# A change to a kernel

A Trainium2 kernel in raw Bass. Each change is traced through the code before it is run; then its result is given, and at the end why.

## The inputs

The reference program's inputs, by name, type and shape:

~~~text
x: float32 [32, 64, 128]
ctx_1024: float32 [32, 64, 128]
fside_BxSx3_0: float32 [32, 64, 3]
L0_attn_gain: float32 []
L0_attn_w_q: float32 [128, 128]
L0_attn_w_k: float32 [128, 128]
L0_attn_w_v: float32 [128, 128]
L0_attn_w_o: float32 [128, 128]
L0_xattn_Wq: float32 [128, 128]
L0_xattn_bq: float32 [128]
L0_xattn_Wk: float32 [128, 128]
L0_xattn_bk: float32 [128]
L0_xattn_Wv: float32 [128, 128]
L0_xattn_bv: float32 [128]
L0_xattn_Wo: float32 [128, 128]
L0_xattn_bo: float32 [128]
L0_ffn_w_gate: int32 [384, 128]
L0_ffn_w_up: int32 [384, 128]
L0_ffn_w_down: int32 [128, 384]
L1_attn_w_q: float32 [128, 128]
L1_attn_s_q: float32 []
L1_attn_b_q: float32 [128]
L1_attn_w_k: float32 [128, 128]
L1_attn_s_k: float32 []
L1_attn_b_k: float32 [128]
L1_attn_w_v: float32 [128, 128]
L1_attn_s_v: float32 []
L1_attn_b_v: float32 [128]
L1_attn_w_o: float32 [128, 128]
L1_attn_s_o: float32 []
L1_attn_b_o: float32 [128]
L1_xattn_Wq: float32 [128, 128]
L1_xattn_bq: float32 [128]
L1_xattn_Wk: float32 [128, 128]
L1_xattn_bk: float32 [128]
L1_xattn_Wv: float32 [128, 128]
L1_xattn_bv: float32 [128]
L1_xattn_Wo: float32 [128, 128]
L1_xattn_bo: float32 [128]
L1_xattn_P: float32 [16, 16]
L1_ffn_w_gate: float32 [384, 128]
L1_ffn_w_up: float32 [384, 128]
L1_ffn_w_down: float32 [128, 384]
L2_attn_w_attn: float32 [128, 384]
L2_attn_w_proj: float32 [128, 128]
L2_xattn_ln_m_g: float32 [128]
L2_xattn_ln_m_b: float32 [128]
L2_xattn_ln_l_g: float32 [128]
L2_xattn_ln_l_b: float32 [128]
L2_xattn_Wq: float32 [128, 1024]
L2_xattn_Wkv: float32 [128, 2048]
L2_xattn_Wout: float32 [1024, 128]
L2_ffn_base_w: float32 [128, 128]
L2_ffn_base_b: float32 [128]
L2_ffn_lora_A: float32 [8, 128, 16]
L2_ffn_lora_B: float32 [8, 16, 128]
L2_ffn_router_w: float32 [8, 128]
L2_ffn_router_b: float32 [8]
L3_attn_Wq: float32 [128, 128]
L3_attn_Wk: float32 [128, 128]
L3_attn_Wv: float32 [128, 128]
L3_attn_conv_q: float32 [128, 4]
L3_attn_conv_k: float32 [128, 4]
L3_attn_conv_v: float32 [128, 4]
L3_attn_Wb: float32 [128, 4]
L3_attn_fir_s: float32 [128, 3]
L3_attn_fir_m: float32 [128, 15]
L3_attn_fir_l: float32 [128, 64]
L3_attn_gW1: float32 [2688, 256]
L3_attn_gb1: float32 [256]
L3_attn_gW2: float32 [256, 20]
L3_attn_gb2: float32 [20]
L3_attn_log_tau: float32 [4]
L3_attn_eps_logit: float32 [4, 5]
L3_attn_norm_w: float32 [32]
L3_attn_Wo: float32 [128, 128]
L3_xattn_Wq: float32 [128, 128]
L3_xattn_bq: float32 [128]
L3_xattn_Wk: float32 [128, 128]
L3_xattn_bk: float32 [128]
L3_xattn_Wv: float32 [128, 128]
L3_xattn_bv: float32 [128]
L3_xattn_Wo: float32 [128, 128]
L3_xattn_bo: float32 [128]
L3_ffn_router_w: float32 [128, 8]
L3_ffn_w1: float32 [8, 128, 128]
L3_ffn_w2: float32 [8, 128, 128]
L3_ffn_shared_gate_up: float32 [128, 256]
L3_ffn_shared_down: float32 [128, 128]
L3_ffn_shared_gate_w: float32 [128, 1]
~~~

## The kernel

This version passes the check below. Parts that the changes do not touch are left out, as marked.

~~~python
from contextlib import ExitStack
import numpy as np
import concourse.bass as bass
from concourse import mybir
ALU = mybir.AluOpType
ACT = mybir.ActivationFunctionType
AX = mybir.AxisListType.X
F32 = mybir.dt.float32
I32 = mybir.dt.int32
P = 128
SEQ = 64
B = 32
# ... lines 13 to 15 left out
TS = 2
ST = TS * P
# ... lines 18 to 31 left out
def constants():
# ... lines 33 to 35 left out
    c["ident"] = (i == j)
# ... lines 37 to 67 left out
    at, n = {}, 0
    for name, w in widths:
        at[name] = (n, w)
# ... lines 71 to 98 left out
    def up(self, name=None):
        self.n += 1
        if name:
            self.also(name)
        return self.sem, 1
# ... lines 104 to 106 left out
    def at(self, name, stream=None):
        return self.sem, self.known[(*self.label, (stream or self.stream).round, name)] if self.known else 1
# ... lines 109 to 131 left out
def decoder(nc, x, ctx_in, coords, const_d, aw_d, raw_d, intw_d, cw_d, stat_d, fd_d, out, known):
    es = ExitStack()
    with es:
# ... lines 135 to 138 left out
        X = sb("X", [P, NT, P])
# ... lines 140 to 156 left out
        T, A, V, G, S = nc.tensor, nc.scalar, nc.vector, nc.gpsimd, nc.sync
# ... lines 158 to 163 left out
        for s, st in enumerate(streams):
# ... lines 165 to 197 left out
        ident = cc("ident")
# ... lines 199 to 243 left out
        def vector_prologue():
# ... lines 245 to 253 left out
            V.tensor_reduce(s9[:, :], w9, AX, ALU.max, apply_absolute_value=True).then_inc(*v.up())
# ... lines 255 to 257 left out
            V.tensor_reduce(SM[:, 0:4], sq4, AX, ALU.add).then_inc(*v.up("l0a.sums"))
# ... lines 259 to 328 left out
        def tensor_prologue():
# ... lines 330 to 332 left out
            for k in range(4):
                if k >= 2:
                    T.wait_ge(*a.at(f"ctx.columns{k - 2}"))
                for j in range(4):
                    m = T.transpose(PS[k % 2][:, 0, j * P:(j + 1) * P], ctok[:, 4 * k + j, :], ident)
# ... lines 338 to 340 left out
            for w in range(9):
                m = T.transpose(PS[1][:, 1 + w // 4, (w % 4) * P:(w % 4 + 1) * P], q9t[:, w, :], ident)
            m.then_inc(*p.up("l1f.weights_t"))
            T.wait_ge(*v.at("l0a.weights"))
            for w in range(4):
                m = T.transpose(PS[0][:, 1, w * P:(w + 1) * P], sq4[:, w, :], ident)
            m.then_inc(*p.up("l0a.weights_t"))
            T.wait_ge(*a.at("ctx.normed"))
            for k in range(4, 8):
                T.wait_ge(*a.at(f"ctx.columns{k - 2}"))
                for j in range(4):
                    m = T.transpose(PS[k % 2][:, 0, j * P:(j + 1) * P], cnt[:, 4 * (k - 4) + j, :], ident)
                m.then_inc(*p.up(f"ctx.columns{k}"))
        def scalar_prologue():
# ... lines 355 to 357 left out
            for k in range(4):
                A.wait_ge(*p.at(f"ctx.columns{k}"))
                A.copy(CT[:, 4 * k * P:4 * (k + 1) * P], PS[k % 2][:, 0, :]).then_inc(*a.up(f"ctx.columns{k}"))
# ... lines 361 to 365 left out
            for k in range(3):
                n = min(4, 9 - 4 * k)
                A.copy(L1F[:, 4 * k:4 * k + n, :],
                       PS[1][:, 1 + k, 0:n * P].rearrange("p (w d) -> p w d", d=P)).then_inc(*a.up())
            A.wait_ge(*p.at("l0a.weights_t"))
            A.copy(L0A[:, :, :], PS[0][:, 1, :].rearrange("p (w d) -> p w d", d=P)).then_inc(*a.up())
            for k in range(4, 8):
                A.wait_ge(*p.at(f"ctx.columns{k}"))
                A.copy(CN[:, 4 * (k - 4) * P:4 * (k - 3) * P], PS[k % 2][:, 0, :]).then_inc(*a.up(f"ctx.columns{k}"))
# ... lines 375 to 401 left out
        def pool_norm(st, k, factor=1.0, eps=1e-5):
# ... lines 403 to 412 left out
        def keep_clock(st, bank, first, second):
            for _ in range(second if st.s else first):
                T.matmul(st.ps[:, bank, 0:ST], lhsT=ident, rhs=CC[:, 0:ST], start=True, stop=True)
        def tensor_norm(st, k, early=()):
# ... lines 417 to 424 left out
            for j in range(TS):
                m = T.transpose(st.ps[:, 0, j * P:(j + 1) * P], st.xn[:, j, :], ident)
            m.then_inc(*st.pe.up(f"{k}.xt"))
            yield
        def scalar_norm(st, k, early=()):
# ... lines 430 to 433 left out
            A.copy(st.xt[:, :], st.ps[:, 0, 0:ST]).then_inc(*st.act.up(f"{k}.xt"))
            yield
        def tensor_values(st, k, src, weight, bank):
# ... lines 437 to 441 left out
            m.then_inc(*st.pe.up(f"{k}.values"))
        def scalar_values(st, k, bank):
            A.wait_ge(*st.pe.at(f"{k}.values"))
            for g in range(2):
                rows = slice(64 * g, 64 * g + 64)
                A.copy(st.vo[rows, :, g, :, 0:HD],
                       st.ps[rows, bank, 0:SQ * SEQ].rearrange("p (n h d) -> p n h d", h=2, d=HD)).then_inc(
                    *st.act.up(f"{k}.values{g}"))
        def vector_softmax(st, k, width, E):
            v = st.dve
            for r in range(GR):
# ... lines 453 to 458 left out
                V.tensor_reduce(mx, sc3, AX, ALU.max).then_inc(*v.up())
# ... lines 460 to 464 left out
        def scalar_softmax(st, k, parts, scale):
            def kept(u, r):
                A.wait_ge(*u.pe.at(f"{k}.turned{r}"))
                A.copy(parts(u)[1][:, 512 * r:512 * r + 512], u.ps[:, r, :]).then_inc(*u.act.up(f"{k}.turned{r}"))
            E = parts(st)[0]
# ... lines 470 to 480 left out
        def tensor_softmax(st, k, parts, weigh, lag):
            E = parts(st)[0]
            for r in range(GR):
                yield
                T.wait_ge(*st.act.at(f"{k}.exps{r}"))
                for n in range(4):
                    m = T.transpose(st.ps[:, r, n * P:(n + 1) * P], E[:, (4 * r + n) * P:(4 * r + n + 1) * P], ident)
# ... lines 488 to 532 left out
        def tensor_features(st, k):
            yield
            T.wait_ge(*st.dve.at(f"{k}.weighed"))
            for j in range(TS):
                m = T.transpose(st.ps[:, 1, j * P:(j + 1) * P], st.on[:, j, :], ident)
# ... lines 538 to 551 left out
        def tensor_attention(st, k, w, src, mix=False, rope=False):
# ... lines 553 to 607 left out
        def scalar_attention(st, k, w, masks=None, mix=None, rope=False, scale_v=1.0, own=False):
# ... lines 609 to 650 left out
        def vector_attention(st, k, w, masks=None, mix=None, rope=None, scale_o=1.0):
# ... lines 652 to 677 left out
                    V.wait_ge(*v.now())
                    V.tensor_tensor(rq[:, 0, :, :], rq[:, 0, :, :], rq[:, 1, :, :], ALU.add).then_inc(
                        *v.up(f"{k}.rotated"))
                    yield
                    V.wait_ge(*v.now())
                    for n, (dst, mask) in enumerate(((qm, "parity"), (km, "pair"))):
                        V.tensor_scalar(dst[:, :, 0, :], rq[:, 0, n, :].rearrange("p (q t) -> p q t", q=SQ),
                                        cc(mask)[:, 0:1], None, ALU.mult).then_inc(*v.up(f"{k}.operands" if n else None))
                else:
                    for h in range(2):
                        o = masks + 2 * h
                        V.tensor_scalar(qm[:, :, h, :], ps[:, 0, 0:ST].rearrange("p (q t) -> p q t", q=SQ),
                                        MASKS[:, o:o + 1], MASKS[:, o + 1:o + 2], ALU.mult, ALU.add).then_inc(
                            *v.up(f"{k}.operands" if h else None))
            yield
            yield from vector_softmax(st, k, SEQ, E)
            yield from vector_weigh(st, k, None)
            yield
            yield
            V.wait_ge(*st.pool.at(f"{k}.xb"))
            yield from vector_project(st, k, scale_o, st.xb[:, :, :])
            yield
        def pool_attention(st, k, w):
            yield from pool_norm(st, k)
            G.wait_ge(*st.dve.at(f"{k}.xn1"))
            G.tensor_tensor(st.xb[:, :, :], st.x[:, :, :], bc(w(f"{k}_bo"), 1, TS), ALU.add).then_inc(
                *st.pool.up(f"{k}.xb"))
            for _ in range(5):
                yield
        def tensor_l0_attention(st):
            k, ps, ar = "L0a", st.ps, st.ar
            w = L0A[:, :, :].rearrange("p w d -> p (w d)")
            qf = ar[:, 0:512].rearrange("p (j n) -> p j n", j=TS)
            vt, mm = ar[:, 1024:1024 + ST], ar[:, 2048:2560]
            g4 = ar[:, 1536:2048].rearrange("p (a b n) -> p a b n", a=2, b=2)
            yield from tensor_norm(st, k)
            T.wait_ge(*st.act.at(f"{k}.xt"))
            for j in range(TS):
                T.matmul(ps[:, j, 0:2 * P], lhsT=st.xt[:, j * P:(j + 1) * P], rhs=w[:, 0:2 * P], start=True, stop=True)
            T.matmul(ps[:, 2, 0:ST], lhsT=w[:, 2 * P:3 * P], rhs=st.xt[:, :], start=True, stop=True).then_inc(
                *st.pe.up(f"{k}.qkv"))
            yield
            yield
            keep_clock(st, 3, 3, 3)
            yield
            T.wait_ge(*st.dve.at(f"{k}.qk"))
            for q in range(SQ):
                rows = slice(SEQ * (q % 2), SEQ * (q % 2) + SEQ)
                m = T.matmul(ps[:, q % 2, (q // 2) * P:(q // 2 + 1) * P], lhsT=qf[rows, q // 2, 0:P],
# ... lines 727 to 732 stand in the diff
            for q in range(SQ):
                m = T.matmul(ps[:, 3, q * P:(q + 1) * P], lhsT=g4[:, q % 2, q // 2, :], rhs=w[:, 3 * P:4 * P],
                             start=True, stop=True)
            m.then_inc(*st.pe.up(f"{k}.mixed"))
            yield
            T.wait_ge(*st.act.at(f"{k}.mixed"))
            for q in range(SQ):
                rows = slice(SEQ * (q % 2), SEQ * (q % 2) + SEQ)
                m = T.matmul(ps[rows, 3, (q // 2) * P:(q // 2 + 1) * P], lhsT=vt[:, q * SEQ:(q + 1) * SEQ],
                             rhs=mm[:, q * P:(q + 1) * P], start=True, stop=True)
            m.then_inc(*st.pe.up(f"{k}.out"))
            yield
        def scalar_l0_attention(st):
            k, ps, ar, a = "L0a", st.ps, st.ar, st.act
            sq = ar[:, 512:1024].rearrange("p (j n d) -> p j n d", j=TS, d=HD)
            pq = ps[:, 0:TS, 0:2 * P].rearrange("p j (n d) -> p j n d", d=HD)
            g4 = ar[:, 1536:2048].rearrange("p (a b n) -> p a b n", a=2, b=2)
# ... lines 750 to 756 stand in the diff
            A.activation(g4, g4, ACT.Exp, scale=0.125).then_inc(*a.up(f"{k}.exps"))
            yield
            A.wait_ge(*st.pe.at(f"{k}.mixed"))
            A.copy(ar[:, 2048:2560], ps[:, 3, :]).then_inc(*a.up(f"{k}.mixed"))
            yield
            yield
        def vector_rsqrt(v, y, x_, tmp):
            yi, xi = y.bitcast(I32), x_.bitcast(I32)
            yield
            V.wait_ge(*v.now())
            V.tensor_scalar(yi, xi, 1, None, ALU.logical_shift_right).then_inc(*v.up())
            yield
            V.wait_ge(*v.now())
            V.tensor_scalar(yi, yi, -1, 0x5f3759df, ALU.mult, ALU.add).then_inc(*v.up())
            for _ in range(3):
                yield
                V.wait_ge(*v.now())
                V.tensor_tensor(tmp, y, x_, ALU.mult).then_inc(*v.up())
                yield
                V.wait_ge(*v.now())
                V.scalar_tensor_tensor(tmp, tmp, -0.5, y, ALU.mult, ALU.mult).then_inc(*v.up())
                yield
                V.wait_ge(*v.now())
                V.scalar_tensor_tensor(y, tmp, 1.5, y, ALU.add, ALU.mult).then_inc(*v.up())
            yield
        def vector_l0_attention(st):
            k, ps, ar, v = "L0a", st.ps, st.ar, st.dve
            qk = ar[:, 0:512].rearrange("p (j n d) -> p j n d", j=TS, d=HD)
            sq = ar[:, 512:1024].rearrange("p (j n d) -> p j n d", j=TS, d=HD)
            pq = ps[:, 0:TS, 0:2 * P].rearrange("p j (n d) -> p j n d", d=HD)
            ss = st.sc[:, 64:128].rearrange("p (j n) -> p j n", j=TS)
            g4 = ar[:, 1536:2048].rearrange("p (a b n) -> p a b n", a=2, b=2)
            mx = st.sc[:, 128:132].rearrange("p (a b) -> p a b", a=2)
            yield from vector_norm(st, k)
            yield
            V.wait_ge(*st.act.at(f"{k}.squares"))
            V.tensor_reduce(ss, sq, AX, ALU.add).then_inc(*v.up())
            yield
            yield from vector_rsqrt(v, st.sc[:, 256:320], st.sc[:, 64:128], st.sc[:, 320:384])
            V.wait_ge(*v.now())
            V.tensor_tensor(st.sc[:, 64:128], st.sc[:, 64:128], st.sc[:, 256:320], ALU.mult).then_inc(*v.up())
            yield
            V.wait_ge(*v.now())
            V.tensor_scalar(ss, ss, float(1 / np.sqrt(HD)), 1e-4, ALU.mult, ALU.add).then_inc(*v.up())
            yield
            V.wait_ge(*v.now())
            V.reciprocal(ss, ss).then_inc(*v.up())
            yield
            V.wait_ge(*v.now())
# ... lines 806 to 812 left out
            V.tensor_reduce(mx, g4, AX, ALU.max).then_inc(*v.up())
# ... lines 814 to 818 left out
            V.tensor_reduce(mx, g4, AX, ALU.add).then_inc(*v.up())
# ... lines 820 to 892 left out
        def scalar_part_a(st):
            for i in range(NITER):
# ... lines 895 to 902 left out
                A.copy(XT[:, st.cols], st.ps[:, 0, 0:ST]).then_inc(*st.act.up("L1f.xt"))
                yield
        def vector_part_a(st):
            v = st.dve
            for i in range(NITER):
# ... lines 908 to 915 left out
                V.tensor_reduce(st.sc[:, 4:5], XT[:, st.cols], AX, ALU.max, apply_absolute_value=True).then_inc(*v.up())
# ... lines 917 to 938 left out
        bank = [PS[n // 4][:, n % 4, :] for n in range(8)]
# ... lines 940 to 949 left out
        def scalar_cross_weights(name, first):
# ... lines 951 to 953 left out
            for b in range(2):
                for g in range(2):
                    A.copy(heads[:, b, g, :, :], bank[3 + 2 * g + b].rearrange("p (c d) -> p c d", d=P)).then_inc(
                        *main.act.up(f"{name}.kept" if b and g else None))
        def tensor_scales(name, most):
            p, v, n = main.pe, main.dve, most.shape[1]
            T.wait_ge(*v.at(f"{name}.most"))
            for j in range(n):
                m = T.transpose(bank[7][0:1, j * P:(j + 1) * P], most[:, j:j + 1], ident)
# ... lines 963 to 966 left out
        def vector_scales(name, n, dst, factor=None):
# ... lines 968 to 970 left out
            V.tensor_reduce(top[:, 0:n], bank[7][0:1, 0:n * P].rearrange("p (a b) -> p a b", a=n), AX,
# ... lines 972 to 983 left out
        def tensor_idle(b, n):
            for _ in range(n):
                T.matmul(bank[b], lhsT=ident, rhs=CC[:, 0:512], start=True, stop=True)
# ... lines 987 to 993 left out
        def tensor_angles(n):
            for j in range(4):
                m = T.transpose(bank[n % 2][0:8, j * P:(j + 1) * P], sc8[:, 4 * n + j, :], ident)
# ... lines 997 to 1017 left out
            tensor_scales("up", AM[:, 12:14])
# ... lines 1019 to 1052 left out
        def scalar_rotation(n):
            for c in range(2):
                A.wait_ge(*main.pe.at(f"rotation{n}{c}"))
                A.copy(ROT[:, c, 512 * n:512 * n + 512], bank[ROTATION[n][c]]).then_inc(*main.act.up(f"rotation{n}{c}"))
        def scalar_angles(n):
            A.wait_ge(*main.pe.at(f"angles{n}"))
            A.copy(XQ[n % 2][0:8, :], bank[n % 2][0:8, :]).then_inc(*main.act.up(f"angles{n}"))
        def scalar_l1_ffn():
# ... lines 1061 to 1076 left out
            for c in range(NC):
                for n in range(6):
                    e = 6 * c + n
                    A.wait_ge(*p.at(f"hidden{e}"))
                    A.copy((U if n < 3 else Gt)[:, n % 3, c * CH:(c + 1) * CH], bank[e % 8]).then_inc(*a.up(f"hidden{e}"))
# ... lines 1082 to 1095 left out
            A.copy(G1S[0:80, :], bank[2][0:80, 0:256]).then_inc(*a.up("gate.sums"))
# ... lines 1097 to 1120 left out
        def vector_l1_ffn():
# ... lines 1122 to 1144 left out
            V.tensor_reduce(AM[:, 12:14], AM[:, 1:11].rearrange("p (a b) -> p a b", a=2), AX, ALU.max).then_inc(
# ... lines 1146 to 1165 left out
            V.tensor_reduce(AM[:, 12:13], AM[:, 1:5], AX, ALU.max).then_inc(*v.up("gated.most"))
# ... lines 1167 to 1180 left out
            V.tensor_reduce(AM[:, 12:13], AM[:, 1:5], AX, ALU.max).then_inc(*v.up("product.most"))
# ... lines 1182 to 1207 left out
        def vector_prepare_c():
# ... lines 1209 to 1214 left out
            V.tensor_reduce(PR5[:, 28:32], PR5[:, 4:24].rearrange("p (h c) -> p h c", c=5), AX, ALU.add).then_inc(*v.up())
# ... lines 1216 to 1274 left out
        def scalar_l2_attention(st):
# ... lines 1276 to 1291 left out
            A.copy(st.ot[:, :], st.ps[:, 1, 0:ST]).then_inc(*a.up(f"{k}.features"))
# ... lines 1293 to 1345 left out
        def tensor_cross(st):
            G2, O2 = (cross_w[:, m:m + 2, :, :].rearrange("p m c d -> p (m c) d") for m in (0, 2))
            for n in range(len(JOBS) + LAG["out"]):
# ... lines 1349 to 1378 left out
                if n == 1:
                    for q in range(SQ):
                        m = T.transpose(st.ps[:, 3, q * P:(q + 1) * P], st.kvt[:, q, :], ident)
                    m.then_inc(*st.pe.up("L2x.tokens"))
                    yield
                for st, j in at_lag(st, n, LAG["turn"]):
                    d = Cross(st, j)
                    T.wait_ge(*st.dve.at(f"{d.name}.shares"))
                    for o in range(0, 4 * P, P):
                        m = T.transpose(d.bank[:, o:o + P], d.buf[:, o:o + P], ident)
# ... lines 1389 to 1401 left out
        def scalar_cross(st):
            for n in range(len(JOBS) + LAG["weigh"]):
                for st, j in at_lag(st, n, LAG["weigh"]):
# ... lines 1405 to 1407 left out
                    A.copy(d.weighed, d.sums.rearrange("p q g t -> p g q t")).then_inc(*st.act.up(f"{d.name}.weighed"))
                    yield
                for st, j in at_lag(st, n, 0):
                    d = Cross(st, j)
                    A.wait_ge(*st.pe.at(f"{d.name}.queries"))
                    A.copy(d.buf.rearrange("p (q g t) -> p q g t", q=2, g=4),
                           d.bank.rearrange("p (g q t) -> p q g t", g=4, q=2)).then_inc(*st.act.up(f"{d.name}.queries"))
                    yield
                for st, j in at_lag(st, n, LAG["turn"]):
                    d = Cross(st, j)
                    A.wait_ge(*st.pe.at(f"{d.name}.turned"))
                    A.copy(d.buf, d.bank).then_inc(*st.act.up(f"{d.name}.turned"))
# ... lines 1420 to 1425 left out
        def vector_cross(st):
            for n in range(len(JOBS) + LAG["out"]):
                for st, j in at_lag(st, n, LAG["turn"]):
# ... lines 1429 to 1431 left out
                    V.tensor_reduce(d.total, d.blocks, AX, ALU.add).then_inc(*v.up())
# ... lines 1433 to 1439 left out
                for st, j in at_lag(st, n, LAG["scores"]):
# ... lines 1441 to 1443 left out
                    V.tensor_reduce(d.most, scores, AX, ALU.max).then_inc(*v.up())
# ... lines 1445 to 1475 left out
        def vector_ranks(v, lg, gt, cnt, ties=None):
# ... lines 1477 to 1484 left out
                V.tensor_tensor(ties, ties, bc(cc("before").rearrange("p (e j) -> p e j", e=NE), 1, TS),
                                ALU.mult).then_inc(*v.up())
# ... lines 1487 to 1491 left out
            V.tensor_reduce(cnt, gt, AX, ALU.add).then_inc(*v.up())
            yield
        def tensor_l2_ffn(st):
# ... lines 1495 to 1507 left out
            for j in range(TS):
                m = T.transpose(ps[:, 0, j * P:(j + 1) * P], ws[:, j, :], ident)
# ... lines 1510 to 1519 left out
        def scalar_l2_ffn(st):
# ... lines 1521 to 1527 left out
            A.copy(st.ar[:, ST:2 * ST], st.ps[:, 0, 0:ST]).then_inc(*st.act.up(f"{k}.shares_t"))
            yield
            yield
        def vector_l2_ffn(st):
# ... lines 1532 to 1542 left out
            V.tensor_reduce(mx, lg, AX, ALU.max).then_inc(*v.up())
# ... lines 1544 to 1553 left out
            V.tensor_reduce(mx, lg, AX, ALU.add).then_inc(*v.up())
# ... lines 1555 to 1561 left out
            V.wait_ge(*v.now())
            V.tensor_tensor(lg, lg, bc(mx, 2, NE), ALU.mult).then_inc(*v.up())
            yield
            V.wait_ge(*v.now())
            for j in range(TS):
                V.tensor_tensor(ws[:, j, :].rearrange("p (e r) -> p e r", e=NE),
                                p3[:, j, 0:P].rearrange("p (e r) -> p e r", e=NE), bc(lg[:, j, :], 2, P // NE),
                                ALU.mult).then_inc(*v.up(f"{k}.shares" if j else None))
            yield
            V.wait_ge(*st.pool.at(f"{k}.xb"))
            V.wait_ge(*st.pe.at(f"{k}.out"))
            V.tensor_tensor(st.x[:, :, :], st.xb[:, :, :], ps[:, 2, 0:ST].rearrange("p (j d) -> p j d", d=P),
                            ALU.add).then_inc(*v.up(f"{k}.x"))
            yield
        def pool_l2_ffn(st):
            k = "L2f"
            yield from pool_norm(st, k)
            G.wait_ge(*st.dve.at(f"{k}.xn1"))
            G.tensor_tensor(st.xb[:, :, :], st.x[:, :, :], bc(wc("L2f_bb"), 1, TS), ALU.add).then_inc(
                *st.pool.up(f"{k}.xb"))
            for _ in range(3):
                yield
        class Delta:
            def __init__(self, st):
                ar, sc, ps = st.ar, st.sc, st.ps
                def pairs(o):
                    return ar[:, o:o + 512].rearrange("p (n k) -> p n k", k=64)
                def chunks(o):
                    return ar[:, o:o + 256].rearrange("p (n k) -> p n k", k=32)
                self.s3 = ar[:, 0:768]
                self.qk = ar[:, 0:512].rearrange("p (c t) -> p c t", c=2)
                self.k_t, self.early_squares = ar[:, 256:512], ar[:, 0:1024]
                self.th = ar[:, 768:1536]
                self.yv, self.pc = chunks(1024), chunks(1280)
                self.paths = ar[:, 1536:2816].rearrange("p (j c n) -> p j c n", j=TS, c=5)
                self.bv, self.wv = ar[:, 2816:3072].rearrange("p (j n) -> p j n", j=TS), chunks(2816)
                self.vp = ar[:, 3072:3072 + SQ * (SEQ + 1)].rearrange("p (q t) -> p q t", q=SQ)
                self.v_t = self.vp[:, :, 1:SEQ + 1]
                self.gram, self.lt = pairs(3584), pairs(4096)
                self.fir = [ar[:, o:o + 512] for o in (3584, 4608)]
                self.up = [pairs(4608 + 512 * n) for n in range(5)]
                self.acc, self.pcw = ar[:, 5120:5632], pairs(5120)
                self.g32 = pairs(7168)
                self.tc, self.tt, self.ttw = chunks(7680), chunks(7936), pairs(8192)
                self.zv = self.tc
                self.xtp = st.kvt[:, :, 0:SEQ + 3]
                self.beta, self.dd, self.br = (sc[:, o:o + 8].rearrange("p (h j) -> p h j", j=TS) for o in (8, 48, 56))
                self.ss, self.rr = (sc[:, o:o + 16].rearrange("p (k h j) -> p k h j", k=2, j=TS) for o in (16, 32))
                self.ddw = sc[:, 608:624].rearrange("p (n g) -> p n g", g=2)
# ... lines 1611 to 1617 stand in the diff
                self.halves = [slice(64 * b, 64 * b + 64) for b in range(2)]
        def filter_taps():
            one = [(0, s) for s in range(3)] + [(2, s) for s in (0, *range(2, 13), *range(13, 64, 2))]
            two = [(1, s) for s in range(15)] + [(2, s) for s in (1, *range(14, 64, 2))]
            assert len(one) == len(two) == 41
            return list(zip(one, two))
        def tensor_l3_attention(st):
            k, ps, sc, d = "L3a", st.ps, st.sc, Delta(st)
            p, a, v = st.pe, st.act, st.dve
            taps = filter_taps()
            def products(name, bank, lhs, rhs, width=32):
                for n in range(8):
                    for rows in d.halves:
                        m = T.matmul(ps[rows, bank, n * width:(n + 1) * width], lhsT=lhs[rows, n, :], rhs=rhs(rows, n),
                                     start=True, stop=True)
                m.then_inc(*p.up(name))
            def filters(count):
                for pair in taps[:count]:
                    for c, (f, shift) in enumerate(pair):
                        K, at = FILTERS[f]
                        first = 0 if shift < 2 else shift
                        o = 0 if f == 2 else ST
                        for r, rows in enumerate(d.halves):
                            out_ = ps[64 * c:64 * c + 64, r, o:o + ST].rearrange("p (q t) -> p q t", q=SQ)
                            tap = (at + K - 1 - shift) * 64
                            starts = shift == (1 if f == 2 and c else 0)
                            if not starts:
                                first = shift
                            m = T.matmul(out_[:, :, first:SEQ], lhsT=FD[rows, tap:tap + 64],
                                         rhs=d.vp[rows, :, first + 1 - shift:SEQ + 1 - shift], start=starts,
                                         stop=(shift == K - 1 or (f == 2 and shift == K - 2)))
                del taps[:count]
                if not taps:
                    m.then_inc(*p.up(f"{k}.fir"))
            yield from tensor_norm(st, k)
            T.wait_ge(*a.at(f"{k}.xt"))
            T.wait_ge(*st.pool.at(f"{k}.padded"))
            for n in range(3):
                for tap in range(4):
                    o = (4 * n + tap) * P
                    m = T.matmul(ps[:, n // 2, (n % 2) * ST:(n % 2 + 1) * ST], lhsT=wc("L3a_cw")[:, o:o + P],
                                 rhs=d.xtp[:, :, tap:tap + SEQ], start=(tap == 0), stop=(tap == 3))
                if n:
                    m.then_inc(*p.up(f"{k}.{'qkv'[n]}"))
            yield
            T.wait_ge(*a.at(f"{k}.xt_tokens"))
            for j in range(TS):
                m = T.matmul(ps[:, 2, j * 4:j * 4 + 4], lhsT=st.xt[:, j * P:(j + 1) * P], rhs=wc("L3a_Wb"),
                             start=True, stop=True)
# ... lines 1667 to 1677 left out
            for j in range(TS):
                m = T.transpose(ps[:, 3, j * P:(j + 1) * P], d.s3[:, 512 + j * P:512 + (j + 1) * P], ident)
# ... lines 1680 to 1701 left out
            for n in range(1, 5):
# ... lines 1703 to 1713 left out
                else:
# ... lines 1715 to 1717 left out
                    for j in range(TS):
                        for r in range(2):
                            o = (2 * j + r) * P
                            T.transpose(ps[:, 0, o:o + P], d.fir[r][:, ST + j * P:ST + (j + 1) * P], ident)
                            m = T.matmul(ps[:, 1, o // 2:o // 2 + 64], lhsT=d.fir[r][:, j * P:(j + 1) * P],
                                         rhs=cc("ident64"), start=True, stop=True)
                    m.then_inc(*p.up(f"{k}.filtered"))
                yield
            T.wait_ge(*v.at(f"{k}.inverse4"))
            T.wait_ge(*v.at(f"{k}.bv"))
            products(f"{k}.y", 2, d.ttw, lambda rows, n: d.bv[rows, n % TS, 32 * (n // TS):32 * (n // TS) + 32])
            yield
            T.wait_ge(*v.at(f"{k}.across"))
            T.wait_ge(*v.at(f"{k}.y"))
            products(f"{k}.z", 3, d.g32, lambda rows, n: d.yv[rows, n, :])
            yield
            T.wait_ge(*v.at(f"{k}.z"))
            products(f"{k}.w", 2, d.ttw, lambda rows, n: d.zv[rows, n, :])
            yield
            T.wait_ge(*v.at(f"{k}.w"))
            T.wait_ge(*v.at(f"{k}.lt"))
            products(f"{k}.delta", 3, d.lt, lambda rows, n: d.wv[rows, n, :])
            yield
            T.wait_ge(*a.at(f"{k}.filtered"))
            for c in range(2):
                T.matmul(ps[:, 1 + c, 0:ST], lhsT=wc("L3a_gW1")[:, c * P:(c + 1) * P], rhs=st.xt[:, :],
                         start=True, stop=False)
            yield
            keep_clock(st, 0, 3, 0)
            yield
            T.wait_ge(*v.at(f"{k}.whole.moments"))
            for j in range(TS):
                m = T.transpose(ps[0:80, 0, j * P:(j + 1) * P], sc[:, 320 + 80 * j:400 + 80 * j], ident)
            m.then_inc(*p.up(f"{k}.moments"))
            yield
            T.wait_ge(*a.at(f"{k}.moments"))
            for c in range(2):
                m = T.matmul(ps[:, 1 + c, 0:ST], lhsT=G1S[0:80, c * P:(c + 1) * P], rhs=d.sT,
                             start=False, stop=True)
            m.then_inc(*p.up(f"{k}.hidden"))
            yield
            T.wait_ge(*a.at(f"{k}.gelu"))
            for j in range(TS):
                out_ = ps[:, 2, ST + j * 32:ST + j * 32 + 20]
                for c in range(2):
                    T.matmul(out_, lhsT=d.hg[:, c * ST + j * P:c * ST + (j + 1) * P],
                             rhs=wc("L3a_gW2")[:, c * 20:(c + 1) * 20], start=(c == 0), stop=False)
                m = T.matmul(out_, lhsT=cc("one_row")[0:1, :], rhs=wc("L3a_gb2")[0:1, :], start=False, stop=True)
            m.then_inc(*p.up(f"{k}.logits"))
            yield
# ... lines 1768 to 1779 stand in the diff
            T.wait_ge(*v.at(f"{k}.mixture"))
            for j in range(TS):
                m = T.transpose(ps[:, 3, j * P:(j + 1) * P], d.o[:, j * P:(j + 1) * P], ident)
            m.then_inc(*p.up(f"{k}.mixture_t"))
            yield
            T.wait_ge(*a.at(f"{k}.mixture_t"))
            for j in range(TS):
                m = T.matmul(ps[:, 3, ST + j * P:ST + (j + 1) * P], lhsT=st.ot[:, j * P:(j + 1) * P], rhs=wc("L3a_Wo"),
                             start=True, stop=True)
            m.then_inc(*p.up(f"{k}.out"))
            yield
        loads = []
        def table_for(function):
            n = 24 + len(loads)
            loads.append(function)
            A.activation(SM[0:1, n:n + 1], cc("one_row")[0:1, 0:1], function)
        def scalar_l3_attention(st):
            k, ps, sc, d = "L3a", st.ps, st.sc, Delta(st)
            p, a, v, g = st.pe, st.act, st.dve, st.pool
            yield
            A.wait_ge(*p.at(f"{k}.xt"))
            A.copy(d.xtp[:, :, 3:SEQ + 3], ps[:, 0, 0:ST].rearrange("p (q t) -> p q t", q=SQ)).then_inc(*a.up(f"{k}.xt"))
            yield
            A.wait_ge(*a.now())
            A.copy(st.xt[:, :].rearrange("p (q t) -> p q t", q=SQ), d.xtp[:, :, 3:SEQ + 3]).then_inc(
                *a.up(f"{k}.xt_tokens"))
            yield
            A.wait_ge(*p.at(f"{k}.k"))
            A.activation(d.th[:, 0:512], ps[:, 0, :], ACT.Tanh, scale=0.5).then_inc(*a.up(f"{k}.tanh_qk"))
            yield
            A.wait_ge(*p.at(f"{k}.v"))
            A.activation(d.th[:, 512:768], ps[:, 1, 0:ST], ACT.Tanh, scale=0.5).then_inc(*a.up(f"{k}.tanh_v"))
            yield
            A.wait_ge(*p.at(f"{k}.beta"))
            A.activation(d.beta.rearrange("p h j -> p j h"), ps[:, 2, 0:8].rearrange("p (j h) -> p j h", h=4), ACT.Tanh,
                         scale=0.5).then_inc(*a.up(f"{k}.beta"))
            yield
            A.wait_ge(*v.at(f"{k}.twice_qk"))
            A.square(d.acc, d.s3[:, 0:512]).then_inc(*a.up(f"{k}.squares"))
            yield
            A.wait_ge(*v.at(f"{k}.twice_v"))
            A.wait_ge(*g.at(f"{k}.padded"))
            A.activation(d.v_t, d.s3[:, 512:768].rearrange("p (q t) -> p q t", q=SQ), ACT.Copy, scale=0.5).then_inc(
                *a.up(f"{k}.v"))
            yield
            A.wait_ge(*p.at(f"{k}.v_tokens"))
            A.activation(d.paths[:, :, 3, :], ps[:, 3, 0:ST].rearrange("p (j n) -> p j n", j=TS), ACT.Copy,
                         scale=0.5).then_inc(*a.up(f"{k}.path_v"))
            yield
            A.wait_ge(*p.at(f"{k}.grams1"))
            A.copy(d.gram, d.grams[:, :, 64:128]).then_inc(*a.up(f"{k}.gram"))
            A.copy(d.lt, d.grams[:, :, 0:64]).then_inc(*a.up(f"{k}.local"))
            yield
            for n in range(4):
                A.wait_ge(*v.at(f"{k}.turned{n}"))
                for c in range(2):
                    A.activation(d.ttw[:, :, 32 * c:32 * c + 32], d.tt, ACT.Copy, scale=cc("halves")[:, c:c + 1]).then_inc(
                        *a.up(f"{k}.wide{n}" if c else None))
                if n == 3:
                    yield
                    A.wait_ge(*p.at(f"{k}.fir"))
                    A.wait_ge(*v.at(f"{k}.across"))
                    for r in range(2):
                        A.copy(d.fir[r], ps[:, r, :]).then_inc(*a.up(f"{k}.fir{r}"))
                yield
                if n < 3:
                    yield
            yield
            A.wait_ge(*p.at(f"{k}.filtered"))
            for j in range(TS):
                A.copy(d.paths[:, j, 0:2, :].rearrange("p f (r n) -> p f r n", r=2),
                       ps[:, 0, j * ST:(j + 1) * ST].rearrange("p (r f n) -> p f r n", r=2, f=2)).then_inc(*a.up())
            A.copy(d.paths[:, :, 2, :], ps[:, 1, 0:ST].rearrange("p (j n) -> p j n", j=TS)).then_inc(
                *a.up(f"{k}.filtered"))
            yield
            A.wait_ge(*a.now())
            A.square(d.early_squares.rearrange("p (j n) -> p j n", j=TS), d.paths[:, :, 0:4, :].rearrange(
                "p j c n -> p j (c n)")).then_inc(*a.up(f"{k}.early_squares"))
            yield
            for _ in range(4):
                yield
            A.wait_ge(*v.at(f"{k}.path_delta"))
            A.square(d.pr[:, 0:ST].rearrange("p (j n) -> p j n", j=TS), d.paths[:, :, 4, :]).then_inc(
                *a.up(f"{k}.path_squares"))
            yield
            table_for(ACT.Gelu)
            yield
            A.wait_ge(*p.at(f"{k}.moments"))
            A.copy(d.sT, ps[0:80, 0, 0:ST]).then_inc(*a.up(f"{k}.moments"))
            yield
            A.wait_ge(*p.at(f"{k}.hidden"))
            for c in range(2):
                A.activation(d.hg[:, c * ST:(c + 1) * ST], ps[:, 1 + c, 0:ST], ACT.Gelu,
                             bias=wc("L3a_gb1")[:, c:c + 1]).then_inc(*a.up(f"{k}.gelu" if c else None))
            yield
            table_for(ACT.Exp)
            yield
# ... lines 1877 to 1883 stand in the diff
            A.copy(st.ot[:, :], ps[:, 3, 0:ST]).then_inc(*a.up(f"{k}.mixture_t"))
            yield
            yield
        def vector_l3_attention(st):
            one = slice(st.s, st.s + 1)
            k, ps, sc, d = "L3a", st.ps, st.sc, Delta(st)
            p, a, v, b = st.pe, st.act, st.dve, st.dve
            def mask(n, name, mark=None):
                V.wait_ge(*a.at(f"{k}.gram"))
                V.tensor_tensor(d.up[n], d.gram, bc(cc(name), 1, 8), ALU.mult).then_inc(*v.up(f"{k}.{mark or f'mask{n}'}"))
            def vector_head_norms():
                for u in (st,):
                    yield
                    V.wait_ge(*u.dve.at(f"{k}.norms"))
                yield from vector_rsqrt(b, SC[:, one, 32:48], SC[:, one, 16:32], SC[:, one, 256:272])
                V.reciprocal(SC[:, one, 48:56], SC[:, one, 24:32]).then_inc(*b.up())
                yield
                V.wait_ge(*b.now())
                V.tensor_tensor(SC[:, one, 48:56], SC[:, one, 48:56], SC[:, one, 8:16], ALU.mult).then_inc(*b.up())
                V.tensor_tensor(SC[:, one, 56:64], SC[:, one, 40:48], SC[:, one, 8:16], ALU.mult).then_inc(*b.up())
                yield
                V.wait_ge(*b.now())
                ddw = SC[:, one, 608:624].rearrange("p s (n g) -> p s n g", g=2)
                V.tensor_tensor(ddw, bc(SC[:, one, 48:56], 3, 2), bc(bc(cc("halves"), 1, 8), 1, 1), ALU.mult).then_inc(
                    *b.up(f"{k}.whole.norms"))
                yield
            def vector_norm_moments():
                squares, norms = (SC[:, one, 320:480].rearrange("p s (n m) -> p s n m", m=4)[:, :, :, m] for m in (1, 3))
                for u in (st,):
                    yield
                    V.wait_ge(*u.dve.at(f"{k}.moments"))
                yield from vector_rsqrt(b, SC[:, one, 112:152], squares, SC[:, one, 152:192])
                V.wait_ge(*b.now())
                V.tensor_tensor(norms, squares, SC[:, one, 112:152], ALU.mult).then_inc(*b.up(f"{k}.whole.moments"))
                yield
            def vector_path_shares():
                lh = SC[:, one, 64:104].rearrange("p s (n c) -> p s n c", c=5)
                mx = SC[:, one, 104:112]
                yield
                V.wait_ge(*a.at(f"{k}.whole.exps"))
                V.tensor_reduce(mx, lh, AX, ALU.add).then_inc(*b.up())
                yield
                V.wait_ge(*b.now())
                V.reciprocal(mx, mx).then_inc(*b.up())
                yield
                V.wait_ge(*b.now())
                mh = mx.rearrange("p s (j h) -> p s j h", j=TS)
                V.tensor_tensor(mh, mh, bc(bc(PR5[:, 24:28], 1, TS), 1, 1), ALU.mult).then_inc(*b.up())
                yield
# ... lines 1933 to 1986 left out
            def moments(s_, c, src, mark=None, **kw):
                V.tensor_reduce(stt[:, :, 4 * c.start:4 * c.stop, s_], src, AX, ALU.add, **kw).then_inc(*v.up(mark))
# ... lines 1989 to 2014 left out
                else:
                    V.tensor_tensor(d.ttw, d.ttw, ps[:, 3, :].rearrange("p (n k) -> p n k", k=64),
                                    ALU.subtract).then_inc(*v.up(f"{k}.inverse4"))
                yield
            V.wait_ge(*p.at(f"{k}.y"))
            V.tensor_copy(d.yv, d.bank[2]).then_inc(*v.up(f"{k}.y"))
            yield
            V.wait_ge(*a.at(f"{k}.filtered"))
            moments(0, early, path_heads(early))
            yield
            V.wait_ge(*p.at(f"{k}.z"))
            V.tensor_tensor(d.zv, d.bank[3], dd8, ALU.mult).then_inc(*v.up(f"{k}.z"))
            moments(2, early, path_heads(early), apply_absolute_value=True)
            yield
            V.wait_ge(*p.at(f"{k}.w"))
            V.tensor_tensor(d.wv, d.yv, d.bank[2], ALU.subtract).then_inc(*v.up(f"{k}.w"))
            yield
            V.wait_ge(*a.at(f"{k}.early_squares"))
            moments(1, early, d.early_squares.rearrange("p (j n d) -> p j n d", j=TS, d=32))
            yield
            V.wait_ge(*p.at(f"{k}.delta"))
            for j in range(TS):
                V.tensor_tensor(d.paths[:, j, 4, :].rearrange("p (h d) -> p h d", h=4),
                                ps[:, 3, 0:256].rearrange("p (h j d) -> p h j d", h=4, j=TS)[:, :, j, :],
                                bc(d.rr[:, 0, :, j], 2, 32), ALU.mult).then_inc(*v.up(f"{k}.path_delta" if j else None))
            yield
            V.wait_ge(*v.now())
            moments(0, late, path_heads(late))
            moments(2, late, path_heads(late), apply_absolute_value=True)
            yield
            V.wait_ge(*a.at(f"{k}.path_squares"))
            moments(1, late, d.pr[:, 0:ST].rearrange("p (j n d) -> p j n d", j=TS, d=32), mark=f"{k}.moments")
            yield from vector_norm_moments()
            yield
            yield
            yield
            lg = sc[:, 64:104].rearrange("p (j n) -> p j n", j=TS)
            lh = lg.rearrange("p j (h c) -> p j h c", c=5)
            logits = ps[:, 2, ST:ST + 64].rearrange("p (j n) -> p j n", j=TS)[:, :, 0:20].rearrange("p j (h c) -> p j h c", c=5)
            mx = sc[:, 104:112].rearrange("p (j h) -> p j h", j=TS)
            V.wait_ge(*p.at(f"{k}.logits"))
            V.tensor_reduce(mx, logits, AX, ALU.max).then_inc(*v.up())
            yield
            V.wait_ge(*v.now())
            V.tensor_tensor(lh, logits, bc(mx, 3, 5), ALU.subtract).then_inc(*v.up(f"{k}.below"))
            yield from vector_path_shares()
            yield
            V.wait_ge(*v.at(f"{k}.whole.shares"))
            for j in range(TS):
                V.tensor_tensor(d.pr[:, 640 * j:640 * j + 640].rearrange("p (c h d) -> p c h d", c=5, h=4),
# ... lines 2065 to 2070 stand in the diff
                *v.up(f"{k}.mixed_squares"))
            yield from vector_path_rms()
            for u in (st,):
                du = Delta(u)
                V.tensor_tensor(du.o.rearrange("p (n d) -> p n d", d=32), du.mixed.rearrange("p (n d) -> p n d", d=32),
                                bc(u.sc[:, 112:120], 2, 32), ALU.mult).then_inc(*u.dve.up(f"{k}.mixture"))
            yield
            V.wait_ge(*p.at(f"{k}.out"))
            V.tensor_tensor(st.x[:, :, :], st.x[:, :, :], ps[:, 3, ST:2 * ST].rearrange("p (j d) -> p j d", d=P),
                            ALU.add).then_inc(*v.up())
            yield
        def pool_l3_attention(st):
            k, d, g = "L3a", Delta(st), st.pool
            yield
            G.wait_ge(*st.dve.at("L2f.x"))
            G.memset(d.xtp[:, :, 0:3], 0.0).then_inc(*g.up())
            G.memset(d.vp[:, :, 0:1], 0.0).then_inc(*g.up(f"{k}.padded"))
            yield from pool_norm(st, k)
            yield
            yield
            for _ in range(20):
                yield
        def tensor_l3_ffn(st):
            k, ps, ar = "L3f", st.ps, st.ar
            hs, he = ar[:, ST:2 * ST], ar[:, 1024:2048]
            yield from tensor_norm(st, k)
            T.wait_ge(*st.act.at(f"{k}.xt"))
            for j in range(TS):
                m = T.matmul(ps[:, 3, j * 256:j * 256 + NE + 1], lhsT=st.xt[:, j * P:(j + 1) * P], rhs=wc("L3f_in"),
                             start=True, stop=True)
            m.then_inc(*st.pe.up(f"{k}.router"))
            for n in range(2):
                m = T.matmul(ps[:, 2, n * ST:(n + 1) * ST], lhsT=wc("L3f_gu")[:, n * P:(n + 1) * P], rhs=st.xt[:, :],
                             start=True, stop=True)
            m.then_inc(*st.pe.up(f"{k}.shared"))
            yield
            def hidden(n):
                for e in range(4):
                    m = T.matmul(ps[:, e // 2, (e % 2) * ST:(e % 2 + 1) * ST],
                                 lhsT=wc("L3f_w1")[:, (4 * n + e) * P:(4 * n + e + 1) * P], rhs=st.xt[:, :],
                                 start=True, stop=True)
                m.then_inc(*st.pe.up(f"{k}.hidden{n}"))
            def out_(n):
                for j in range(TS):
                    for e in range(4):
                        m = T.matmul(ps[:, 2 + j, e * P:(e + 1) * P], lhsT=he[:, e * ST + j * P:e * ST + (j + 1) * P],
                                     rhs=wc("L3f_w2")[:, (4 * n + e) * P:(4 * n + e + 1) * P], start=True, stop=True)
                    if n:
                        m = T.matmul(ps[:, j, 0:P], lhsT=hs[:, j * P:(j + 1) * P], rhs=wc("L3f_down"),
                                     start=True, stop=True)
# ... lines 2121 to 2152 left out
        def vector_l3_ffn(st):
# ... lines 2154 to 2164 left out
            def vector_expert_ranks():
# ... lines 2166 to 2169 left out
                V.tensor_reduce(sums, lgs, AX, ALU.add).then_inc(*b.up())
# ... lines 2171 to 2182 left out
            def vector_expert_gates():
# ... lines 2184 to 2193 left out
                V.tensor_reduce(SC[:, one, 24:40], SC[:, one, 128:256].rearrange("p s (n k) -> p s n k", k=NE), AX,
# ... lines 2195 to 2223 left out
            V.tensor_reduce(mx, p3[:, :, 0:NE], AX, ALU.max).then_inc(*v.up())
# ... lines 2225 to 2264 left out
        def scalar_part_c(st):
            for i in range(NITER):
                begin(st, "c", i)
                A.copy(st.kvt[:, :, 0:SEQ], CN[:, st.cols].rearrange("p (q t) -> p q t", q=SQ)).then_inc(*st.act.up())
# ... lines 2269 to 2298 left out
def kernel(**inputs):
# ... lines 2300 to 2309 left out
    def pack(table, widths):
        parts = [table[n] for n, _ in widths]
        for p_, (n, w) in zip(parts, widths):
            assert p_.shape == (P, w), (n, p_.shape, w)
        return np.ascontiguousarray(np.concatenate(parts, axis=1))
# ... lines 2315 to 2361 left out
    arrays = {
        "in_x": t["x"].reshape(NTOK, P), "in_ctx": t["ctx_1024"].reshape(NTOK, P),
        "in_coords": t["fside_BxSx3_0"].reshape(NTOK, 3),
        "in_const": np.ascontiguousarray(np.concatenate(list(constants().values()), axis=1)),
# ... lines 2366 to 2376 left out
~~~

## The check

Each version is built for the chip and then run in the instruction-level simulator with its race detector on. The run must end, and the outputs must be finite and agree with the reference within bounds. A version can fail by a data race, a semaphore race, a deadlock, NaN or inf, wrong values, a read of memory that it has not written, or a refusal by the build. The simulator fills memory that was never written with NaN and refuses most reads of bytes that still belong to an earlier tile.

## Change 1, to the kernel above

~~~diff
--- before.py
+++ after.py
@@ -727,6 +727,7 @@
                              rhs=qf[rows, q // 2, P:2 * P], start=True, stop=True)
             m.then_inc(*st.pe.up(f"{k}.scores"))
             yield
+            T.wait_ge(*st.act.at(f"{k}.values"))
             keep_clock(st, 2, 3, 0)
             yield
             T.wait_ge(*st.dve.at(f"{k}.shares"))
@@ -750,7 +751,7 @@
             yield from scalar_norm(st, k)
             A.wait_ge(*st.pe.at(f"{k}.qkv"))
             A.square(sq, pq).then_inc(*a.up(f"{k}.squares"))
-            A.copy(ar[:, 1024:1024 + ST], ps[:, 2, 0:ST]).then_inc(*a.up())
+            A.copy(ar[:, 1024:1024 + ST], ps[:, 2, 0:ST]).then_inc(*a.up(f"{k}.values"))
             yield
             yield
             A.wait_ge(*st.dve.at(f"{k}.below"))
@@ -1611,7 +1612,7 @@
                 self.grams = ps[:, 0:2, :].rearrange("p b (f n) -> p (b f) n", f=4)
                 self.bank = {b: ps[:, b, 0:256].rearrange("p (n k) -> p n k", k=32) for b in (2, 3)}
                 self.pr, self.p4 = ar[:, 3072:4352], ar[:, 1536:2816].rearrange("p (n d) -> p n d", d=32)
-                self.mixed = ps[:, 0, 0:ST]
+                self.mixed = ar[:, 5632:5632 + ST]
                 self.sT, self.hg = ar[0:80, 4352:4352 + ST], ar[:, 4608:5120]
                 self.o, self.sq2 = ar[:, 5120:5376], ar[:, 5376:5632]
                 self.quarters = [slice(32 * b, 32 * b + 32) for b in range(4)]
@@ -1768,12 +1769,6 @@
             keep_clock(st, 3, 5, 1)
             for j in range(TS):
                 yield
-                T.wait_ge(*v.at(f"{k}.parts{j}"))
-                for c in range(5):
-                    o = 640 * j + P * c
-                    m = T.matmul(d.mixed[:, j * P:(j + 1) * P], lhsT=ident, rhs=d.pr[:, o:o + P], start=(c == 0),
-                                 stop=(c == 4))
-            m.then_inc(*p.up(f"{k}.mixed"))
             yield
             keep_clock(st, 2, 5, 1)
             yield
@@ -1877,7 +1872,7 @@
             A.wait_ge(*st.dve.at(f"{k}.below"))
             A.activation(sc[:, 64:104], sc[:, 64:104], ACT.Exp).then_inc(*a.up(f"{k}.whole.exps"))
             yield
-            A.wait_ge(*p.at(f"{k}.mixed"))
+            A.wait_ge(*v.at(f"{k}.mixed"))
             A.square(d.sq2, d.mixed).then_inc(*a.up(f"{k}.mixed_squares"))
             yield
             A.wait_ge(*p.at(f"{k}.mixture_t"))
@@ -2065,6 +2060,10 @@
                                 d.paths[:, j, :, :].rearrange("p c (h d) -> p c h d", h=4),
                                 bc(lg[:, j, :].rearrange("p (h c) -> p c h", c=5), 3, 32),
                                 ALU.mult).then_inc(*v.up(f"{k}.parts{j}"))
+            for j in range(TS):
+                V.wait_ge(*v.at(f"{k}.parts{j}"))
+                V.tensor_reduce(d.mixed[:, j * P:(j + 1) * P], d.pr[:, 640 * j:640 * j + 640].rearrange(
+                    "p (c n) -> p n c", c=5), AX, ALU.add).then_inc(*v.up(f"{k}.mixed" if j else None))
             yield
             V.wait_ge(*a.at(f"{k}.mixed_squares"))
             V.tensor_reduce(sc[:, 104:112], d.sq2.rearrange("p (n d) -> p n d", d=32), AX, ALU.add).then_inc(
~~~

### Trace

**Step 1. Hunks in order.**
- Hunk 1: `tensor_l0_attention` gains `T.wait_ge(*st.act.at(f"{k}.values"))` before `keep_clock(st, 2, 3, 0)` (bank 2, columns 0:256).
- Hunk 2: the ACT copy of bank 2 into `ar[:, 1024:1280]` gets the name `L0a.values`.
- Hunk 3: `Delta.mixed` moves from `ps[:, 0, 0:ST]` to `ar[:, 5632:5888]`.
- Hunk 4: TensorE loses two `parts{j}` waits, ten matmuls into bank 0 and the increment `L3a.mixed`. The yields stay.
- Hunk 5: the ACT square waits for `v.at("L3a.mixed")` instead of `p.at`.
- Hunk 6: VectorE gains two waits on its own `parts{j}` and two `tensor_reduce` instructions from `d.pr` into `d.mixed`.

**Step 2. L0a wait.** Can the wait block for ever? The ACT lines are `A.wait_ge(qkv)`, `A.square(...)`, `A.copy(...).then_inc(*a.up("L0a.values"))`. TensorE has raised `qkv` earlier, and it has also passed `dve.qk`. VectorE needed `act.squares` for that, and the copy follows the square directly on ACT. No wait stands between them. The wait is met. For stream 0 three matmuls follow; for stream 1 there are none. The name does not clash: `scalar_values` records `values0` and `values1` on ACT, and `values` on PE is recorded on `st.pe`, not on `st.act`. This hunk orders an overwrite of bank 2 behind the ACT read of the same bytes.

**Step 3. Space for `mixed`.** The new range is 5632 to 5888.
- `pr` is 3072:4352, `sT` 4352:4608, `hg` 4608:5120, `o` 5120:5376, `sq2` 5376:5632. None overlaps.
- `up[2]` is `pairs(4608 + 1024)`, so 5632:6144, and it does overlap.

Is `up[2]` still live? It belongs to the mask and inverse work, part of which is left out. In the printed lines TensorE waits for `inverse4` and then issues y, z, w and delta, whose operands are `ttw`, `g32`, `lt`, `bv`, `yv`, `zv` and `wv`. VectorE waits for `p.at(delta)` well before the reduce. MATMULs complete in program order, so earlier reads of `up[2]` have ended. `ttw` reaches 8704, so 5888 is in bounds.

**Step 4. The reduce.** For j=0 the input is `pr[:, 0:640]` viewed as [128, 128, 5] with steps 1 and 128; the output is [128, 128]. For j=1 it is 640:1280 into 5760:5888. The parts were written as `(c h d)` with h·d = 128, so c is the slow index and the sum over c equals the sum formed by the identity matmuls. All operands are fp32 in SBUF and the reduction is along the free dimension, which is legal on VectorE. The read after write on one engine needs a semaphore, as the Trainium skill's VectorE page warns in its DRAIN section. `V.wait_ge(*v.at("L3a.parts0"))` and the same line for `parts1` supply it.

**Step 5. Consumers of `mixed`.** ACT waits for `v.at("L3a.mixed")`, raised at j=1. The j=0 reduce has the unnamed previous count on the same semaphore, so the target includes it. `sq2` is then written, VectorE waits for `mixed_squares`, and later reads `du.mixed` for the mixture. The order holds and every byte has been written. ACT's wait needs only VectorE work that does not depend on that square, so no cycle forms.

**Step 6. Waits removed from TensorE.** The removed waits were `parts0` and `parts1`. What did they protect besides `pr`? The TensorE sequence is now:
- `logits` written to `ps[:, 2, ST + j*32 : ST + j*32 + 20]`, which is bank 2, columns 256:276 and 288:308;
- `keep_clock(st, 3, 5, 1)` on bank 3;
- three yields;
- `keep_clock(st, 2, 5, 1)` on bank 2, columns 0:256.

VectorE after `p.at("L3a.logits")` runs `V.tensor_reduce(mx, logits, ...)` and then `V.tensor_tensor(lh, logits, ...)`, both reading bank 2. The second raises `below`. Before the change, `parts0` came after `exps`, and `exps` after `below`, so both reads had ended before the bank 2 matmuls.

Now the last printed same-stream wait on TensorE is `a.at("L3a.gelu")`, which lies before the logits. The next, `v.at("L3a.mixture")`, comes after `keep_clock`. Nothing in this stream orders the matmuls into bank 2 with the two reads.

**Step 7. Do disjoint columns save it?** The matmul writes 0:256 and the reads touch 256:308. The Trainium skill's PSUM page states that a TensorE write and a VectorE read in one bank and quadrant collide even at disjoint columns. All four quadrants are used here.

**Step 8. Can something else order them?** The yields do not emit waits. The other stream's TensorE turns fall between and may wait for a later VectorE instruction, which would imply these reads are over. The round-robin offsets are left out. Time also separates them: stream 0 has five 256-column matmuls on bank 3 first, but stream 1 has only one, followed by one on bank 2. VectorE has to run a reduce, wait for itself, and run the subtraction. A gap in time is no ordering. One counter-fact remains: the earlier L0a `keep_clock` on bank 2 had no printed same-stream wait for the ACT copy and still passed, so cross-stream waits may supply order there and here.

**Step 9. Other bank uses.** Bank 0 is no longer written by the mix, and the `sT` copy is its last printed reader. Bank 3 under `keep_clock(st, 3, 5, 1)` had `path_delta` as its reader, closed by `whole.moments`. ACT reads of bank 2 end at `gelu`, which is waited for.

**Step 10. Weighing.** The values, shapes, space and counts of the new reduce hold. The one open fault is the bank 2 conflict between `keep_clock(st, 2, 5, 1)` and the logits reads, exposed by removing the `parts` waits. It is possible rather than certain on every schedule, since interleaved waits of the other stream may cover it. The forecast is a data race on PSUM bank 2, with a substantial chance of passing.

Verdict before the run: it fails with a data race (chance of passing: 42 in 100).

### Result

The version failed with a data race.

~~~text
PsumBankConflict: PSUM bank conflict (core 0): PE WRITE(PS0) and the earlier DVE READ(PS0) both use PSUM bank 2, partitions 0-31, and nothing orders them: the earlier instruction is DVE instruction #1388 and engine PE is only synchronized with DVE instructions through #1387.
Prior Instruction I-16320 : DVE TensorReduce wait:S[pe_stream0]>=76 out=[dt.float32@SC_set+104:[[1280, 128], [1, 8]]] in=[dt.float32@PS0_set+1280:[[2048, 128], [32, 2], [5, 4], [1, 5]]] op=AluOpType.max axis=AxisListType.X  update:S[dve_stream0]++1
Current Instruction I-8380 :  PE Matmult out=[dt.float32@PS0_set+1024:[[2048, 128], [1, 256]]] in=[dt.float32@CC_set:[[1618, 128], [1, 256]], dt.float32@CC_set:[[1618, 128], [1, 128]]] start_tensor_calc=True stop_tensor_calc=True tile_size=(128, 128) tile_position=(0, 0) 
~~~

## Trying a fix

Step 6 found this. PE's output at PS0_set+1024 is the matmul of `keep_clock(st, 2, 5, 1)`; DVE #1388 at +1280 is the max over `logits`, and PE is synchronized only through #1387. `L3a.below` covers both logits reads, without making PE wait for the reduces.

~~~diff
--- before.py
+++ after.py
@@ -1771,4 +1771,5 @@
                 yield
             yield
+            T.wait_ge(*v.at(f"{k}.below"))
             keep_clock(st, 2, 5, 1)
             yield
~~~

VectorE raises `below` with the subtraction, which follows the maximum reduction, so the wait orders both reads before the bank 2 matmuls. It needs only the logits that TensorE has already issued, and the removed `parts` waits implied it, so a deadlock is unlikely. The remaining risk is a fault that this one hid, such as an unprinted reader of the new `mixed` range or another order lost with `parts`. A pass is likely. Chance of passing: 88 in 100.

The patched version passed the check.

The run confirms that waiting for `below` orders the bank 2 matmuls behind both logits reads; the patched version was not run on a chip. The patch cures the fault and keeps the whole change. It orders those matmuls after both reads, and does not make them wait for the `parts` products or the new reduces. The `L0a.values` wait was not tested alone, so its need is not proven.

## Why change 1 failed

The bytes are disjoint, but the deciding rule is per bank and partitions. It is the rule that the message applies and that step 7 names.

In the passing kernel the same `keep_clock` was protected by the `parts0` and `parts1` waits: `parts{j}` follows `whole.exps`, which follows `below`, raised after both logits reads.

On a chip, overlap of the two would raise `PSUM_COLLISION` and can return wrong logits, by the Trainium skill. Whether the timing makes them overlap was not run.

The trace in hindsight. The forecast was right, and by the reported cause. Steps 6 and 7 decided it, and both hold on the deciding point. The sequence in step 6 leaves out one bare `yield` between the logits and `keep_clock(st, 3, 5, 1)`; a yield emits no wait, so the conclusion stands. Step 8 rested on left-out interleaving of the streams. The result settles its doubt for the L3a pair: no wait of the other stream covered the read. The checks in steps 2 to 5 agree with the patched version, which passed with the new reduce, the new place of `mixed` and the `L0a.values` wait.

To carry over. When work moves off TensorE and its waits go too, list each later TensorE write, warm-up matmuls included, and check that a remaining wait still orders it after other engines' reads and writes of the same PSUM bank and 32-partition quadrant, even at disjoint columns.
